# A change to a kernel

A Trainium2 kernel in Tile for eight cores. Each change is traced through the code before it is run; then its result is given, and at the end why.

## The inputs

From the reference program:

~~~python
kernel_name = 'mk_flamingo_gated_d2_seqx_r8_370c61'
~~~

The reference program's inputs, by name, type and shape, before any split over the cores:

~~~text
x: bfloat16 [64, 64, 128]
ctx_1024: bfloat16 [64, 64, 128]
g_xattn: bfloat16 [2]
g_ffn: bfloat16 [2]
L0_xattn_wq_w: bfloat16 [128, 128]
L0_xattn_wq_b: bfloat16 [128]
L0_xattn_wk_w: bfloat16 [128, 128]
L0_xattn_wk_b: bfloat16 [128]
L0_xattn_wv_w: bfloat16 [128, 128]
L0_xattn_wv_b: bfloat16 [128]
L0_xattn_wo_w: bfloat16 [128, 128]
L0_xattn_wo_b: bfloat16 [128]
L0_ffn_Wg: bfloat16 [128, 8]
L0_ffn_W1: bfloat16 [8, 128, 256]
L0_ffn_W2: bfloat16 [8, 128, 256]
L0_ffn_W3: bfloat16 [8, 256, 128]
L1_xattn_w_sim: bfloat16 [384]
L1_xattn_b_sim: bfloat16 [1]
L1_xattn_W_qv: bfloat16 [512, 128]
L1_xattn_b_qv: bfloat16 [128]
L1_ffn_Wg: bfloat16 [8, 128]
L1_ffn_bg: bfloat16 [8]
L1_ffn_W1: bfloat16 [8, 64, 128]
L1_ffn_W2: bfloat16 [8, 128, 64]
~~~

## The kernel

This version passes the check below.

~~~python
import numpy as np
import concourse.tile as tile
from concourse import bass, mybir
BF = mybir.dt.bfloat16
F16 = mybir.dt.float16
F32 = mybir.dt.float32
AF = mybir.ActivationFunctionType
OP = mybir.AluOpType
AX = mybir.AxisListType
PIECES = [(0, 1), (2, 3)]
def input_shard_spec():
    s = (("core_a", "core_b", "hbm"), None, None)
    return {"x": s, "ctx_1024": s}
def _head_masks():
    d = np.arange(128)
    return np.stack([((d % 32) // 8 == j) for j in range(4)], 1).astype(np.float32)
def kernel(tc: tile.TileContext, ins: dict, outs: list) -> None:
    nc = tc.nc
    out = outs[0]
    mask_d = nc.inline_tensor(_head_masks(), name="mask_d")
    with (
        tc.sbuf_pool(name="w", bufs=1) as W,
        tc.sbuf_pool(name="work", bufs=2) as K,
        tc.psum_pool(name="ps", bufs=2) as PS,
    ):
        def wt(shape, dt, name):
            return W.tile(shape, dt, name=name)
        def kt(shape, dt, name, bufs=2):
            return K.tile(shape, dt, name=name, tag=name, bufs=bufs)
        NB = {"S": 3, "t": 2, "m": 2, "y": 1}
        def bank(tag, shape, dt=F32):
            return PS.tile(list(shape), dt, name="ps_" + tag, tag=tag, bufs=NB[tag])
        x_sb = wt([128, 4, 128], BF, "x_sb")
        c_sb = wt([128, 4, 128], BF, "c_sb")
        w4 = [wt([128, 128], BF, "w4_%d" % i) for i in range(4)]
        msk = wt([128, 4], F32, "msk")
        bcol = wt([128, 4], BF, "bcol")
        rows = wt([11, 128], BF, "rows")
        gts = wt([128, 4], BF, "gts")
        bgb = wt([128, 8], BF, "bgb")
        W1 = wt([128, 8, 256], BF, "W1")
        W2 = wt([128, 8, 256], BF, "W2")
        W3 = wt([128, 8, 2, 128], BF, "W3")
        Wg0 = wt([128, 8], BF, "Wg0")
        Wqv = wt([128, 4, 128], BF, "Wqv")
        V1 = wt([128, 4, 128], BF, "V1")
        V2 = wt([128, 8, 64], BF, "V2")
        bqv = wt([128, 128], BF, "bqv")
        xv = ins["x"][:, :, :].rearrange("b t d -> (b t) d").rearrange("(i p) d -> p i d", p=128)
        cv = ins["ctx_1024"][:, :, :].rearrange("b t d -> (b t) d").rearrange("(i p) d -> p i d", p=128)
        L0 = "L0_xattn_"
        nc.sync.dma_start(out=x_sb[:], in_=xv)
        nc.scalar.dma_start(out=w4[0][:], in_=ins[L0 + "wk_w"][:, :])
        nc.sync.dma_start(out=c_sb[:], in_=cv)
        nc.scalar.dma_start(out=w4[2][:], in_=ins[L0 + "wq_w"][:, :])
        with nc.allow_non_contiguous_dma("bias columns"):
            for i, k in enumerate(["wq_b", "wk_b", "wv_b", "wo_b"]):
                eng = nc.sync if i < 2 else nc.scalar
                eng.dma_start(out=bcol[:, i:i + 1], in_=ins[L0 + k][:].unsqueeze(1), allow_slow_non_contiguous=True)
        nc.sync.dma_start(out=msk[:], in_=mask_d[:, :])
        nc.scalar.dma_start(out=w4[1][:], in_=ins[L0 + "wv_w"][:, :])
        nc.scalar.dma_start(out=w4[3][:], in_=ins[L0 + "wo_w"][:, :])
        nc.sync.dma_start(out=gts[:, 0:2], in_=ins["g_xattn"][:].unsqueeze(0).to_broadcast([128, 2]))
        nc.sync.dma_start(out=gts[:, 2:4], in_=ins["g_ffn"][:].unsqueeze(0).to_broadcast([128, 2]))
        nc.sync.dma_start(out=Wg0[:], in_=ins["L0_ffn_Wg"][:, :])
        for q in range(2):
            e = slice(4 * q, 4 * q + 4)
            nc.sync.dma_start(out=W1[:, e, :], in_=ins["L0_ffn_W1"][e].rearrange("e c h -> c e h"))
            nc.sync.dma_start(out=W2[:, e, :], in_=ins["L0_ffn_W2"][e].rearrange("e c h -> c e h"))
            nc.sync.dma_start(out=W3[:, e].rearrange("p e k c -> p (e k) c"),
                              in_=ins["L0_ffn_W3"][e].rearrange("e (k p) c -> p (e k) c", p=128))
        nc.sync.dma_start(out=V1[:], in_=ins["L1_ffn_W1"][:, :, :].rearrange("e r d -> (e r) d").rearrange("(k p) d -> p k d", p=128))
        nc.sync.dma_start(out=V2[:], in_=ins["L1_ffn_W2"][:, :, :].rearrange("e d r -> d e r"))
        nc.sync.dma_start(out=rows[0:3, :], in_=ins["L1_xattn_w_sim"][:].rearrange("(a d) -> a d", d=128))
        nc.sync.dma_start(out=rows[3:11, :], in_=ins["L1_ffn_Wg"][:, :])
        nc.sync.dma_start(out=bqv[:], in_=ins["L1_xattn_b_qv"][:].unsqueeze(0).to_broadcast([128, 128]))
        nc.sync.dma_start(out=bgb[:], in_=ins["L1_ffn_bg"][:].unsqueeze(0).to_broadcast([128, 8]))
        nc.sync.dma_start(out=Wqv[:], in_=ins["L1_xattn_W_qv"][:, :].rearrange("(k p) c -> p k c", p=128))
        def identity(dt, name):
            t = wt([128, 128], dt, name)
            nc.gpsimd.memset(t[:], 0.0)
            nc.gpsimd.affine_select(out=t[:], in_=t[:], compare_op=OP.not_equal, fill=1.0, base=0,
                                    pattern=[[-1, 128]], channel_multiplier=1)
            return t
        idb = identity(BF, "idb")
        idh = identity(F16, "idh")
        mhalf = wt([128, 2], F32, "mhalf")
        nc.gpsimd.memset(mhalf[:], -0.5)
        Vbd = wt([128, 4, 16, 2, 9], BF, "Vbd")
        nc.gpsimd.memset(Vbd[:], 0.0)
        nc.gpsimd.memset(Vbd[0:64, :, :, 0, 8:9], 1.0)
        nc.gpsimd.memset(Vbd[64:128, :, :, 1, 8:9], 1.0)
        idf = identity(F32, "idf")
        onesh = wt([128, 128], F16, "onesh")
        nc.gpsimd.memset(onesh[:], 1.0)
        Abd = wt([128, 4, 128], F16, "Abd")
        nc.gpsimd.memset(Abd[:], 0.0)
        Bbd = wt([128, 4, 2], F16, "Bbd")
        nc.gpsimd.memset(Bbd[:], 0.0)
        tg = wt([128, 4], F32, "tg")
        nc.scalar.activation(tg[:], gts[:], AF.Tanh)
        bc = wt([128, 4], F32, "bc")
        nc.vector.tensor_copy(bc[:], bcol[:])
        wT = [wt([128, 128], BF, "wT_%d" % i) for i in range(4)]
        def wtrans(i, ev):
            p = bank("t", (128, 128), BF)
            nc.tensor.transpose(p[:], w4[i][:], idb[:])
            ev(wT[i][:], p[:])
        cT = wt([128, 512], BF, "cT")
        KT = wt([128, 512], F16, "KT")
        def prep_k():
            wtrans(0, nc.scalar.copy)
            p = bank("t", (128, 512), BF)
            for i in range(4):
                nc.tensor.transpose(p[:, i * 128:(i + 1) * 128], c_sb[:, i, :], idb[:])
            nc.scalar.copy(cT[:], p[:])
            wtrans(2, nc.scalar.copy)
            p = bank("m", (128, 512))
            nc.tensor.matmul(p[:], wT[0][:], cT[:], start=True, stop=True)
            nc.scalar.activation(KT[:], p[:], AF.Identity, bias=bc[:, 1:2])
        def prep_v():
            wtrans(1, nc.scalar.copy)
            wtrans(3, nc.scalar.copy)
            p = bank("m", (128, 4, 16, 8))
            for i in range(4):
                nc.tensor.matmul(p[:, i].rearrange("p h d -> p (h d)"), cT[:, i * 128:(i + 1) * 128], wT[1][:], start=True, stop=True)
            for i in range(4):
                for b in range(2):
                    s = slice(64 * b, 64 * b + 64)
                    nc.scalar.copy(Vbd[s, i, :, b, 0:8], p[s, i])
        xr = wt([128, 4, 128], F32, "xr")
        def prep_xr():
            p = bank("m", (128, 128))
            nc.tensor.matmul(p[:], bcol[:, 2:3].to_broadcast([128, 128]), wT[3][:], start=True, stop=False)
            nc.tensor.matmul(p[:], bcol[:, 3:4].to_broadcast([128, 128]), idb[:], start=False, stop=True)
            t = kt([128, 128], F32, "t_b")
            nc.scalar.activation(t[:], p[:], AF.Copy, scale=tg[:, 0:1])
            for i in range(4):
                nc.gpsimd.tensor_tensor(xr[:, i, :], t[:], x_sb[:, i, :], OP.add)
        def layernorm(src, name, nt):
            st = kt([128, nt, 6], F32, "ln_st")
            mv = kt([128, nt, 2], F32, "ln_mv")
            for i in range(nt):
                nc.vector.bn_stats(st[:, i, :], src[i])
                nc.vector.bn_aggr(mv[:, i, :], st[:, i, :])
            ve = kt([128, nt], F32, "ln_ve")
            nc.vector.tensor_scalar(ve[:], mv[:, :, 1], 1e-5, None, OP.add)
            rs = kt([128, nt], F32, "ln_rs")
            nc.gpsimd.tensor_tensor(rs[:], ve[:], mhalf[:, 0:nt], OP.pow)
            y = kt([128, nt, 128], F16, name)
            for i in range(nt):
                nc.vector.tensor_scalar(y[:, i, :], src[i], mv[:, i, 0:1], rs[:, i:i + 1], OP.subtract, OP.mult)
            return y
        def transposed(y, name, nt, ev):
            p = bank("t", (128, nt * 128), F16)
            for i in range(nt):
                nc.tensor.transpose(p[:, i * 128:(i + 1) * 128], y[:, i, :], idh[:])
            r = kt([128, nt * 128], F16, name)
            ev(r[:], p[:])
            return r, p
        def route(lg, nt):
            t8 = kt([128, nt, 8], F32, "rt_t8")
            for i in range(nt):
                nc.vector.max(t8[:, i, :], lg[:, i, :])
            d = kt([128, nt], F32, "rt_d")
            nc.vector.tensor_tensor(d[:], t8[:, :, 0], t8[:, :, 1], OP.subtract)
            th = kt([128, nt], F32, "rt_th")
            nc.scalar.activation(th[:], d[:], AF.Tanh, scale=0.5)
            a = kt([128, nt, 8], F32, "rt_a")
            b = kt([128, nt, 8], F32, "rt_b")
            sh = [128, nt, 8]
            nc.vector.tensor_tensor(a[:], lg[:], t8[:, :, 1:2].to_broadcast(sh), OP.is_ge)
            nc.vector.tensor_tensor(b[:], lg[:], t8[:, :, 0:1].to_broadcast(sh), OP.is_ge)
            nc.vector.tensor_scalar(a[:], a[:], 0.5, None, OP.mult)
            nc.vector.tensor_tensor(b[:], b[:], a[:], OP.subtract)
            nc.vector.tensor_tensor(b[:], b[:], th[:].unsqueeze(2).to_broadcast(sh), OP.mult)
            C = kt([128, nt, 8], F16, "rt_C")
            nc.vector.tensor_tensor(C[:], a[:], b[:], OP.add)
            return C
        x1 = wt([128, 4, 128], F32, "x1")
        def attn_q(ts):
            nt = len(ts)
            n = nt * 128
            xn = layernorm([x_sb[:, t, :] for t in ts], "xn", nt)
            xT, _ = transposed(xn, "xT", nt, nc.vector.tensor_copy)
            p = bank("m", (128, n))
            nc.tensor.matmul(p[:], wT[2][:], xT[:], start=True, stop=True)
            Q = kt([128, n], F16, "Q")
            nc.scalar.activation(Q[:], p[:], AF.Identity, bias=bc[:, 0:1])
            Qm = kt([128, 4, n], F16, "Qm")
            for j in range(4):
                nc.vector.tensor_scalar(Qm[:, j, :], Q[:], msk[:, j:j + 1], None, OP.mult)
            return Qm
        def attn_s(ts, Qm):
            nt = len(ts)
            Ps = []
            for g in range(4):
                S = bank("S", (128, nt, 256))
                r = slice(32 * g, 32 * g + 32)
                for i, t in enumerate(ts):
                    for b in range(2):
                        nc.tensor.matmul(
                            S[64 * b:64 * b + 64, i, :],
                            KT[r, t * 128 + b * 64:t * 128 + b * 64 + 64],
                            Qm[r, :, i * 128 + b * 64:i * 128 + b * 64 + 64],
                            start=True, stop=True)
                P = kt([128, nt, 256], BF, "P", bufs=8)
                nc.scalar.activation(P[:], S[:], AF.Exp, scale=float(1 / np.sqrt(8.0)))
                Ps.append(P)
            return Ps
        def attn_o(ts, Ps):
            nt = len(ts)
            at = kt([64, 2 * nt, 128], F16, "at")
            for i, t in enumerate(ts):
                O = bank("m", (64, 16, 2, 9))
                for h in range(16):
                    nc.tensor.matmul(O[:, h].rearrange("p b n -> p (b n)"),
                                     Ps[h // 4][:, i, 64 * (h % 4):64 * (h % 4) + 64],
                                     Vbd[:, t, h].rearrange("p b n -> p (b n)"),
                                     start=True, stop=True)
                rs = kt([64, 16, 2], F32, "rs")
                nc.vector.reciprocal(rs[:], O[:, :, :, 8])
                nc.vector.tensor_tensor(
                    at[:, 2 * i:2 * i + 2, :].rearrange("p b (h d) -> p h b d", d=8),
                    O[:, :, :, 0:8], rs[:].unsqueeze(3).to_broadcast([64, 16, 2, 8]), OP.mult)
            p = bank("t", (128, nt * 128), F16)
            for b in range(2 * nt):
                nc.tensor.transpose(p[:, 64 * b:64 * b + 64], at[:, b, :], idh[0:64, 0:64])
            aT = kt([128, nt * 128], F16, "aT")
            nc.scalar.copy(aT[:], p[:])
            p = bank("m", (128, nt, 128))
            for i in range(nt):
                nc.tensor.matmul(p[:, i], aT[:, i * 128:(i + 1) * 128], wT[3][:], start=True, stop=True)
            s = slice(ts[0], ts[0] + nt)
            nc.vector.scalar_tensor_tensor(x1[:, s, :], p[:], tg[:, 0:1], xr[:, s, :], OP.mult, OP.add)
        def ffn0_pre(ts):
            nt = len(ts)
            y = layernorm([x1[:, t, :] for t in ts], "hn", nt)
            hT, _ = transposed(y, "hT", nt, nc.vector.tensor_copy)
            p = bank("m", (128, nt, 8))
            for i in range(nt):
                nc.tensor.matmul(p[:, i], hT[:, i * 128:(i + 1) * 128], Wg0[:], start=True, stop=True)
            lg = kt([128, nt, 8], F32, "lg")
            nc.vector.tensor_copy(lg[:], p[:])
            return hT, route(lg, nt)
        x2 = wt([128, 4, 128], F32, "x2")
        def ffn0(ts, hT, C):
            nt = len(ts)
            n = nt * 128
            eu = 2 // nt
            xc = kt([128, 8, n], F16, "xc")
            cs = kt([128, 8, n], F16, "cs")
            ne = 4 // nt
            for e0 in range(0, 8, ne):
                cb = bank("t", (128, ne, n))
                for k in range(ne):
                    for i in range(nt):
                        nc.tensor.matmul(cb[:, k, i * 128:(i + 1) * 128],
                                         C[:, i, e0 + k:e0 + k + 1].to_broadcast([128, 128]), idh[:],
                                         start=True, stop=True)
                nc.scalar.copy(cs[:, e0:e0 + ne], cb[:])
                for k in range(ne):
                    nc.gpsimd.tensor_tensor(xc[:, e0 + k], hT[:], cs[:, e0 + k], OP.mult)
            y = bank("y", (128, nt, 128))
            for e0 in range(0, 8, eu):
                h = bank("S", (128, eu, 2, n))
                for f in range(eu):
                    for k in range(2):
                        nc.tensor.matmul(h[:, f, k], W1[:, e0 + f, k * 128:(k + 1) * 128], hT[:], start=True, stop=True)
                s = kt([128, eu, 2, n], BF, "s", bufs=4)
                nc.scalar.activation(s[:], h[:], AF.Silu)
                g = bank("S", (128, eu, 2, n))
                for f in range(eu):
                    for k in range(2):
                        nc.tensor.matmul(g[:, f, k], W2[:, e0 + f, k * 128:(k + 1) * 128], xc[:, e0 + f, :], start=True, stop=True)
                m = kt([128, eu, 2, n], BF, "mm", bufs=3)
                nc.vector.tensor_tensor(m[:], s[:], g[:], OP.mult)
                for f in range(eu):
                    e = e0 + f
                    for i in range(nt):
                        for k in range(2):
                            nc.tensor.matmul(y[:, i], m[:, f, k, i * 128:(i + 1) * 128], W3[:, e, k, :],
                                             start=(e == 0 and i == 0 and k == 0), stop=(e == 7 and k == 1),
                                             skip_group_check=True)
            for i, t in enumerate(ts):
                nc.vector.scalar_tensor_tensor(x2[:, t, :], y[:, i], tg[:, 2:3], x1[:, t, :], OP.mult, OP.add)
        V1T = wt([128, 4, 128], BF, "V1T")
        V2T = wt([128, 4, 128], BF, "V2T")
        rcol = wt([128, 11], F32, "rcol")
        rcolb = wt([128, 11], BF, "rcolb")
        tbq = wt([128, 128], F32, "tbq")
        tg2 = wt([128, 1], F32, "tg2")
        bgf = wt([128, 8], F32, "bgf")
        def late_weights():
            p = bank("t", (128, 4, 128), BF)
            for i in range(4):
                nc.tensor.transpose(p[:, i, :], V1[:, i, :], idb[:])
            nc.scalar.copy(V1T[:], p[:])
            p = bank("t", (128, 4, 128), BF)
            for i in range(4):
                nc.tensor.transpose(p[:, i, :], V2[:, 2 * i:2 * i + 2, :].rearrange("p e r -> p (e r)"), idb[:])
            nc.scalar.copy(V2T[:], p[:])
            p = bank("t", (128, 11), BF)
            nc.tensor.transpose(p[:], rows[:], idb[0:11, 0:11])
            nc.scalar.copy(rcol[:], p[:])
            nc.gpsimd.tensor_copy(rcolb[:], rcol[:])
            nc.gpsimd.tensor_scalar(tbq[:], bqv[:], tg[:, 1:2], 1.0, OP.mult, OP.mult)
            nc.gpsimd.tensor_scalar(tg2[:], tg[:, 3:4], 2.0, 1.0, OP.mult, OP.mult)
            nc.gpsimd.tensor_copy(bgf[:], bgb[:])
        x3 = wt([128, 4, 128], F32, "x3")
        def bidaf(ts):
            nt = len(ts)
            n = nt * 128
            xb = kt([128, nt, 128], F32, "xb")
            for i, t in enumerate(ts):
                nc.gpsimd.tensor_tensor(xb[:, i], x2[:, t, :], tbq[:], OP.add)
            en = layernorm([x2[:, t, :] for t in ts], "en", nt)
            eT, pT = transposed(en, "eT", nt, nc.vector.tensor_copy)
            ew = kt([128, n], F16, "ew")
            nc.scalar.activation(ew[:], pT[:], AF.Identity, scale=rcol[:, 2:3], bias=rcol[:, 1:2])
            S = bank("m", (128, nt, 80))
            for i, t in enumerate(ts):
                for b in range(2):
                    col = i * 128 + b * 64
                    nc.tensor.matmul(S[64 * b:64 * b + 64, i, 0:64], ew[:, col:col + 64],
                                     cT[:, t * 128 + b * 64:t * 128 + b * 64 + 64], start=True, stop=True)
                nc.tensor.matmul(S[:, i, 64:65], eT[:, i * 128:(i + 1) * 128], rcolb[:, 0:1], start=True, stop=True)
            nm = kt([128, nt], F32, "nm")
            nc.vector.tensor_reduce(nm[:], S[:, :, 0:64], AX.X, OP.max, negate=True)
            rm = kt([128, nt], F32, "rm")
            nc.vector.tensor_tensor(rm[:], S[:, :, 64], nm[:], OP.subtract)
            sm = kt([128, nt], F32, "sm")
            for i, t in enumerate(ts):
                for b in range(2):
                    s = slice(64 * b, 64 * b + 64)
                    nc.scalar.activation(Abd[s, t, 64 * b:64 * b + 64], S[s, i, 0:64], AF.Exp,
                                         bias=nm[s, i:i + 1], accum_out=sm[s, i:i + 1])
            rc = kt([128, nt], F32, "rc")
            nc.vector.reciprocal(rc[:], sm[:])
            dg = kt([128, nt, 128], F16, "dg")
            p = bank("t", (128, n))
            for i, t in enumerate(ts):
                nc.vector.tensor_scalar(dg[:, i], idh[:], rc[:, i:i + 1], None, OP.mult)
                nc.tensor.matmul(p[:, i * 128:(i + 1) * 128], Abd[:, t], dg[:, i], start=True, stop=True)
            AT = kt([128, n], F16, "AT")
            nc.scalar.copy(AT[:], p[:])
            p = bank("m", (128, n))
            for i, t in enumerate(ts):
                nc.tensor.matmul(p[:, i * 128:(i + 1) * 128], c_sb[:, t, :], AT[:, i * 128:(i + 1) * 128], start=True, stop=True)
            hq = kt([128, n], F16, "hq")
            nc.scalar.copy(hq[:], p[:])
            F2 = kt([128, n], F16, "F2")
            nc.vector.tensor_tensor(F2[:], eT[:], hq[:], OP.mult)
            p = bank("t", (nt, 2, 64))
            nc.tensor.transpose(p[:].rearrange("p b i -> p (b i)"), rm[:], idf[:])
            m2 = kt([nt, 2], F32, "m2")
            nc.vector.reduce_max(m2[:], p[:], AX.X)
            rb = kt([nt, 2, 64], F32, "rb")
            nc.vector.tensor_tensor(rb[:], p[:], m2[:].unsqueeze(2).to_broadcast([nt, 2, 64]), OP.subtract)
            nc.scalar.activation(rb[:], rb[:], AF.Exp)
            p = bank("t", (128, nt))
            nc.tensor.transpose(p[:], rb[:].rearrange("p b i -> p (b i)"), idf[0:nt, 0:nt])
            for b in range(2):
                s = slice(64 * b, 64 * b + 64)
                nc.vector.tensor_copy(Bbd[s, ts[0]:ts[0] + nt, b], p[s, :])
            p = bank("t", (128, 2, nt, 2))
            for i, t in enumerate(ts):
                nc.tensor.matmul(p[:, 0, i], en[:, i, :], Bbd[:, t, :], start=True, stop=True)
                nc.tensor.matmul(p[:, 1, i], onesh[:], Bbd[:, t, :], start=True, stop=True)
            rsum = kt([128, nt, 2], F32, "rsum")
            nc.vector.reciprocal(rsum[:], p[:, 1])
            hc = kt([128, nt, 2], F16, "hc")
            nc.vector.tensor_tensor(hc[:], p[:, 0], rsum[:], OP.mult)
            F3 = kt([128, n], F16, "F3")
            nc.vector.tensor_tensor(F3[:].rearrange("p (b i) -> p b i", i=64), eT[:].rearrange("p (b i) -> p b i", i=64),
                                    hc[:].rearrange("p i b -> p (i b)").unsqueeze(2).to_broadcast([128, 2 * nt, 64]), OP.mult)
            z = bank("m", (128, nt, 128))
            for i in range(nt):
                for k, f in enumerate([eT, hq, F2, F3]):
                    nc.tensor.matmul(z[:, i], f[:, i * 128:(i + 1) * 128], Wqv[:, k, :], start=(k == 0), stop=(k == 3))
            for i, t in enumerate(ts):
                nc.vector.scalar_tensor_tensor(x3[:, t, :], z[:, i], tg[:, 1:2], xb[:, i], OP.mult, OP.add)
        xo = wt([128, 4, 128], BF, "xo")
        def ffn1(ts):
            nt = len(ts)
            n = nt * 128
            nb = 4 // nt
            y = layernorm([x3[:, t, :] for t in ts], "hn4", nt)
            hT, _ = transposed(y, "hT4", nt, nc.vector.tensor_copy)
            p = bank("m", (128, nt, 8))
            for i in range(nt):
                nc.tensor.matmul(p[:, i], hT[:, i * 128:(i + 1) * 128], rcolb[:, 3:11], start=True, stop=True)
            lg = kt([128, nt, 8], F32, "lg")
            nc.vector.tensor_tensor(lg[:], p[:], bgf[:].unsqueeze(1).to_broadcast([128, nt, 8]), OP.add)
            ge = []
            for q in range(0, 4, nb):
                h = bank("S", (128, nb, n))
                for k in range(nb):
                    nc.tensor.matmul(h[:, k], V1T[:, q + k, :], hT[:], start=True, stop=True)
                g = kt([128, nb, n], BF, "ge", bufs=4)
                nc.scalar.activation(g[:], h[:], AF.Gelu)
                ge.append(g)
            C = route(lg, nt)
            yp = bank("y", (128, nt, 128))
            for q in range(0, 4, nb):
                gb = bank("S", (128, nb, n))
                for k in range(nb):
                    e = 2 * (q + k)
                    for i in range(nt):
                        for f in range(2):
                            nc.tensor.matmul(gb[64 * f:64 * f + 64, k, i * 128:(i + 1) * 128],
                                             C[:, i, e + f:e + f + 1].to_broadcast([128, 64]), idh[:],
                                             start=True, stop=True)
                hg = kt([128, nb, n], BF, "hgm")
                nc.vector.tensor_tensor(hg[:], ge[q // nb][:], gb[:], OP.mult)
                for i in range(nt):
                    for k in range(nb):
                        nc.tensor.matmul(yp[:, i], hg[:, k, i * 128:(i + 1) * 128], V2T[:, q + k, :],
                                         start=(q == 0 and i == 0 and k == 0), stop=(q + k == 3),
                                         skip_group_check=True)
            for i, t in enumerate(ts):
                nc.vector.scalar_tensor_tensor(xo[:, t, :], yp[:, i], tg2[:], x3[:, t, :], OP.mult, OP.add)
        prep_k()
        Qs = [attn_q(ts) for ts in PIECES]
        prep_v()
        prep_xr()
        Pp = [attn_s(ts, q) for ts, q in zip(PIECES, Qs)]
        for ts, p in zip(PIECES, Pp):
            attn_o(ts, p)
        late_weights()
        pre = [ffn0_pre(ts) for ts in PIECES]
        for ts, a in zip(PIECES, pre):
            ffn0(ts, *a)
        for ts in PIECES:
            bidaf(ts)
        every = [wt([128, 8, len(ts) * 128], BF, "every%d" % i) for i, ts in enumerate(PIECES)]
        ov = out[:, :, :].rearrange("b t d -> (b t) d").rearrange("(r i p) d -> p r i d", p=128, i=4)
        with tc.collective(replica_groups=[list(range(8))], shared_outs=[e[:] for e in every], sems=len(PIECES)) as cc:
            for k, ts in enumerate(PIECES):
                ffn1(ts)
                nt = len(ts)
                inc = cc.remote_dma_broadcast_einops(
                    every[k][:], xo[:, ts[0]:ts[0] + nt, :].rearrange("p i d -> p (i d)"),
                    remote_sem=cc.sems[k], repeat="R p f -> S p R f")
                cc.wait_inc(cc.sems[k], inc, acquire=[every[k][:]])
                for i, t in enumerate(ts):
                    nc.sync.dma_start(out=ov[:, :, t], in_=every[k][:, :, i * 128:(i + 1) * 128])
~~~

## The check

Each version is built for the chip and then run in the instruction-level simulator with its race detector on. The run must end, and the outputs must be finite and agree with the reference within bounds. A version can fail by a data race, a semaphore race, a deadlock, NaN or inf, wrong values, a read of memory that it has not written, or a refusal by the build. The simulator fills memory that was never written with NaN and refuses most reads of bytes that still belong to an earlier tile. Tile gives a tile its slot at its first write; tiles of one tag take their slots in the order in which the code first writes them, while other ready work may be reordered; a deadlock over slots is found when the kernel is built.

## Change 1, to the kernel above

~~~diff
--- before.py
+++ after.py
@@ -13,7 +13,8 @@
     return {"x": s, "ctx_1024": s}
 def _head_masks():
     d = np.arange(128)
-    return np.stack([((d % 32) // 8 == j) for j in range(4)], 1).astype(np.float32)
+    return np.concatenate([np.stack([((d % 32) // 8 == j) for j in range(4)], 1),
+                           np.stack([(d // 8 == h) for h in range(16)], 1)], 1).astype(np.float32)
 def kernel(tc: tile.TileContext, ins: dict, outs: list) -> None:
     nc = tc.nc
     out = outs[0]
@@ -33,8 +34,8 @@
         x_sb = wt([128, 4, 128], BF, "x_sb")
         c_sb = wt([128, 4, 128], BF, "c_sb")
         w4 = [wt([128, 128], BF, "w4_%d" % i) for i in range(4)]
-        msk = wt([128, 4], F32, "msk")
-        bcol = wt([128, 4], BF, "bcol")
+        msk = wt([128, 20], F32, "msk")
+        brow = wt([4, 128], BF, "brow")
         rows = wt([11, 128], BF, "rows")
         gts = wt([128, 4], BF, "gts")
         bgb = wt([128, 8], BF, "bgb")
@@ -49,20 +50,41 @@
         xv = ins["x"][:, :, :].rearrange("b t d -> (b t) d").rearrange("(i p) d -> p i d", p=128)
         cv = ins["ctx_1024"][:, :, :].rearrange("b t d -> (b t) d").rearrange("(i p) d -> p i d", p=128)
         L0 = "L0_xattn_"
+        def identity(dt, name):
+            t = wt([128, 128], dt, name)
+            nc.gpsimd.memset(t[:], 0.0)
+            nc.gpsimd.affine_select(out=t[:], in_=t[:], compare_op=OP.not_equal, fill=1.0, base=0,
+                                    pattern=[[-1, 128]], channel_multiplier=1)
+            return t
+        idp = wt([128, 64], F16, "idp")
+        warm = wt([128, 512], BF, "warm")
+        nc.vector.memset(warm[:], 0.0)
+        wact = wt([128, 1], F32, "wact")
+        nc.scalar.activation(wact[:], warm[:, 0:1], AF.Exp)
         nc.sync.dma_start(out=x_sb[:], in_=xv)
         nc.scalar.dma_start(out=w4[0][:], in_=ins[L0 + "wk_w"][:, :])
         nc.sync.dma_start(out=c_sb[:], in_=cv)
         nc.scalar.dma_start(out=w4[2][:], in_=ins[L0 + "wq_w"][:, :])
-        with nc.allow_non_contiguous_dma("bias columns"):
-            for i, k in enumerate(["wq_b", "wk_b", "wv_b", "wo_b"]):
-                eng = nc.sync if i < 2 else nc.scalar
-                eng.dma_start(out=bcol[:, i:i + 1], in_=ins[L0 + k][:].unsqueeze(1), allow_slow_non_contiguous=True)
         nc.sync.dma_start(out=msk[:], in_=mask_d[:, :])
+        idb = identity(BF, "idb")
+        for i, k in enumerate(["wk_b", "wq_b", "wv_b", "wo_b"]):
+            (nc.gpsimd if i < 2 else nc.sync).dma_start(out=brow[i:i + 1, :], in_=ins[L0 + k][:].unsqueeze(0))
+        idh = identity(F16, "idh")
+        mhalf = wt([128, 2], F32, "mhalf")
+        nc.gpsimd.memset(mhalf[:], -0.5)
+        Vbd = wt([128, 4, 16, 2, 9], BF, "Vbd")
+        nc.vector.memset(Vbd[:], 0.0)
+        nc.vector.memset(Vbd[0:64, :, :, 0, 8:9], 1.0)
+        nc.vector.memset(Vbd[64:128, :, :, 1, 8:9], 1.0)
+        onesh = wt([128, 128], F16, "onesh")
+        nc.vector.memset(onesh[:], 1.0)
+        Bbd = wt([128, 4, 2], F16, "Bbd")
+        nc.vector.memset(Bbd[:], 0.0)
         nc.scalar.dma_start(out=w4[1][:], in_=ins[L0 + "wv_w"][:, :])
         nc.scalar.dma_start(out=w4[3][:], in_=ins[L0 + "wo_w"][:, :])
+        nc.sync.dma_start(out=Wg0[:], in_=ins["L0_ffn_Wg"][:, :])
         nc.sync.dma_start(out=gts[:, 0:2], in_=ins["g_xattn"][:].unsqueeze(0).to_broadcast([128, 2]))
         nc.sync.dma_start(out=gts[:, 2:4], in_=ins["g_ffn"][:].unsqueeze(0).to_broadcast([128, 2]))
-        nc.sync.dma_start(out=Wg0[:], in_=ins["L0_ffn_Wg"][:, :])
         for q in range(2):
             e = slice(4 * q, 4 * q + 4)
             nc.sync.dma_start(out=W1[:, e, :], in_=ins["L0_ffn_W1"][e].rearrange("e c h -> c e h"))
@@ -76,31 +98,16 @@
         nc.sync.dma_start(out=bqv[:], in_=ins["L1_xattn_b_qv"][:].unsqueeze(0).to_broadcast([128, 128]))
         nc.sync.dma_start(out=bgb[:], in_=ins["L1_ffn_bg"][:].unsqueeze(0).to_broadcast([128, 8]))
         nc.sync.dma_start(out=Wqv[:], in_=ins["L1_xattn_W_qv"][:, :].rearrange("(k p) c -> p k c", p=128))
-        def identity(dt, name):
-            t = wt([128, 128], dt, name)
-            nc.gpsimd.memset(t[:], 0.0)
-            nc.gpsimd.affine_select(out=t[:], in_=t[:], compare_op=OP.not_equal, fill=1.0, base=0,
-                                    pattern=[[-1, 128]], channel_multiplier=1)
-            return t
-        idb = identity(BF, "idb")
-        idh = identity(F16, "idh")
-        mhalf = wt([128, 2], F32, "mhalf")
-        nc.gpsimd.memset(mhalf[:], -0.5)
-        Vbd = wt([128, 4, 16, 2, 9], BF, "Vbd")
-        nc.gpsimd.memset(Vbd[:], 0.0)
-        nc.gpsimd.memset(Vbd[0:64, :, :, 0, 8:9], 1.0)
-        nc.gpsimd.memset(Vbd[64:128, :, :, 1, 8:9], 1.0)
         idf = identity(F32, "idf")
-        onesh = wt([128, 128], F16, "onesh")
-        nc.gpsimd.memset(onesh[:], 1.0)
-        Abd = wt([128, 4, 128], F16, "Abd")
-        nc.gpsimd.memset(Abd[:], 0.0)
-        Bbd = wt([128, 4, 2], F16, "Bbd")
-        nc.gpsimd.memset(Bbd[:], 0.0)
+        for b in range(2):
+            s = slice(64 * b, 64 * b + 64)
+            nc.gpsimd.tensor_copy(idp[s, :], idh[s, s])
+        wp = bank("t", (128, 512))
+        for i in range(8):
+            nc.tensor.matmul(wp[:], warm[:, 0:128], warm[:], start=True, stop=True)
         tg = wt([128, 4], F32, "tg")
-        nc.scalar.activation(tg[:], gts[:], AF.Tanh)
         bc = wt([128, 4], F32, "bc")
-        nc.vector.tensor_copy(bc[:], bcol[:])
+        bcb = wt([128, 4], BF, "bcb")
         wT = [wt([128, 128], BF, "wT_%d" % i) for i in range(4)]
         def wtrans(i, ev):
             p = bank("t", (128, 128), BF)
@@ -110,29 +117,33 @@
         KT = wt([128, 512], F16, "KT")
         def prep_k():
             wtrans(0, nc.scalar.copy)
+            wtrans(2, nc.scalar.copy)
             p = bank("t", (128, 512), BF)
             for i in range(4):
                 nc.tensor.transpose(p[:, i * 128:(i + 1) * 128], c_sb[:, i, :], idb[:])
             nc.scalar.copy(cT[:], p[:])
-            wtrans(2, nc.scalar.copy)
+            p = bank("t", (128, 4), BF)
+            nc.tensor.transpose(p[:], brow[:], idb[0:4, 0:4])
+            nc.vector.tensor_copy(bc[:], p[:])
+            nc.gpsimd.tensor_copy(bcb[:], bc[:])
             p = bank("m", (128, 512))
             nc.tensor.matmul(p[:], wT[0][:], cT[:], start=True, stop=True)
-            nc.scalar.activation(KT[:], p[:], AF.Identity, bias=bc[:, 1:2])
+            nc.scalar.activation(KT[:], p[:], AF.Identity, bias=bc[:, 0:1])
         def prep_v():
-            wtrans(1, nc.scalar.copy)
-            wtrans(3, nc.scalar.copy)
+            wtrans(1, nc.vector.tensor_copy)
+            wtrans(3, nc.vector.tensor_copy)
             p = bank("m", (128, 4, 16, 8))
             for i in range(4):
                 nc.tensor.matmul(p[:, i].rearrange("p h d -> p (h d)"), cT[:, i * 128:(i + 1) * 128], wT[1][:], start=True, stop=True)
-            for i in range(4):
-                for b in range(2):
-                    s = slice(64 * b, 64 * b + 64)
-                    nc.scalar.copy(Vbd[s, i, :, b, 0:8], p[s, i])
+            for b in range(2):
+                s = slice(64 * b, 64 * b + 64)
+                nc.vector.tensor_copy(Vbd[s, :, :, b, 0:8], p[s])
         xr = wt([128, 4, 128], F32, "xr")
         def prep_xr():
+            nc.scalar.activation(tg[:], gts[:], AF.Tanh)
             p = bank("m", (128, 128))
-            nc.tensor.matmul(p[:], bcol[:, 2:3].to_broadcast([128, 128]), wT[3][:], start=True, stop=False)
-            nc.tensor.matmul(p[:], bcol[:, 3:4].to_broadcast([128, 128]), idb[:], start=False, stop=True)
+            nc.tensor.matmul(p[:], bcb[:, 2:3].to_broadcast([128, 128]), wT[3][:], start=True, stop=False)
+            nc.tensor.matmul(p[:], bcb[:, 3:4].to_broadcast([128, 128]), idb[:], start=False, stop=True)
             t = kt([128, 128], F32, "t_b")
             nc.scalar.activation(t[:], p[:], AF.Copy, scale=tg[:, 0:1])
             for i in range(4):
@@ -162,20 +173,18 @@
             t8 = kt([128, nt, 8], F32, "rt_t8")
             for i in range(nt):
                 nc.vector.max(t8[:, i, :], lg[:, i, :])
+            a = kt([128, nt, 8], F32, "rt_a")
+            c = kt([128, nt, 8], F32, "rt_c")
+            sh = [128, nt, 8]
             d = kt([128, nt], F32, "rt_d")
-            nc.vector.tensor_tensor(d[:], t8[:, :, 0], t8[:, :, 1], OP.subtract)
-            th = kt([128, nt], F32, "rt_th")
-            nc.scalar.activation(th[:], d[:], AF.Tanh, scale=0.5)
-            a = kt([128, nt, 8], F32, "rt_a")
-            b = kt([128, nt, 8], F32, "rt_b")
-            sh = [128, nt, 8]
-            nc.vector.tensor_tensor(a[:], lg[:], t8[:, :, 1:2].to_broadcast(sh), OP.is_ge)
-            nc.vector.tensor_tensor(b[:], lg[:], t8[:, :, 0:1].to_broadcast(sh), OP.is_ge)
-            nc.vector.tensor_scalar(a[:], a[:], 0.5, None, OP.mult)
-            nc.vector.tensor_tensor(b[:], b[:], a[:], OP.subtract)
-            nc.vector.tensor_tensor(b[:], b[:], th[:].unsqueeze(2).to_broadcast(sh), OP.mult)
+            nc.vector.tensor_tensor(d[:], t8[:, :, 0], t8[:, :, 1], OP.add)
+            for i in range(nt):
+                nc.vector.tensor_scalar(a[:, i, :], lg[:, i, :], t8[:, i, 1:2], 0.5, OP.is_ge, OP.mult)
+            nc.vector.scalar_tensor_tensor(c[:], d[:].unsqueeze(2).to_broadcast(sh), -0.5, lg[:], OP.mult, OP.add)
+            th = kt([128, nt, 8], F32, "rt_th")
+            nc.scalar.activation(th[:], c[:], AF.Tanh)
             C = kt([128, nt, 8], F16, "rt_C")
-            nc.vector.tensor_tensor(C[:], a[:], b[:], OP.add)
+            nc.vector.scalar_tensor_tensor(C[:], th[:], 1.0, a[:], OP.add, OP.mult)
             return C
         x1 = wt([128, 4, 128], F32, "x1")
         def attn_q(ts):
@@ -186,7 +195,7 @@
             p = bank("m", (128, n))
             nc.tensor.matmul(p[:], wT[2][:], xT[:], start=True, stop=True)
             Q = kt([128, n], F16, "Q")
-            nc.scalar.activation(Q[:], p[:], AF.Identity, bias=bc[:, 0:1])
+            nc.scalar.activation(Q[:], p[:], AF.Identity, bias=bc[:, 1:2])
             Qm = kt([128, 4, n], F16, "Qm")
             for j in range(4):
                 nc.vector.tensor_scalar(Qm[:, j, :], Q[:], msk[:, j:j + 1], None, OP.mult)
@@ -242,39 +251,42 @@
                 nc.tensor.matmul(p[:, i], hT[:, i * 128:(i + 1) * 128], Wg0[:], start=True, stop=True)
             lg = kt([128, nt, 8], F32, "lg")
             nc.vector.tensor_copy(lg[:], p[:])
-            return hT, route(lg, nt)
+            return y, hT, route(lg, nt)
         x2 = wt([128, 4, 128], F32, "x2")
-        def ffn0(ts, hT, C):
+        def ffn0(ts, hn, hT, C):
             nt = len(ts)
             n = nt * 128
+            ne = 4 // nt
             eu = 2 // nt
-            xc = kt([128, 8, n], F16, "xc")
-            cs = kt([128, 8, n], F16, "cs")
-            ne = 4 // nt
-            for e0 in range(0, 8, ne):
-                cb = bank("t", (128, ne, n))
-                for k in range(ne):
-                    for i in range(nt):
-                        nc.tensor.matmul(cb[:, k, i * 128:(i + 1) * 128],
-                                         C[:, i, e0 + k:e0 + k + 1].to_broadcast([128, 128]), idh[:],
-                                         start=True, stop=True)
-                nc.scalar.copy(cs[:, e0:e0 + ne], cb[:])
-                for k in range(ne):
-                    nc.gpsimd.tensor_tensor(xc[:, e0 + k], hT[:], cs[:, e0 + k], OP.mult)
-            y = bank("y", (128, nt, 128))
+            ss = []
             for e0 in range(0, 8, eu):
                 h = bank("S", (128, eu, 2, n))
                 for f in range(eu):
                     for k in range(2):
                         nc.tensor.matmul(h[:, f, k], W1[:, e0 + f, k * 128:(k + 1) * 128], hT[:], start=True, stop=True)
-                s = kt([128, eu, 2, n], BF, "s", bufs=4)
+                s = kt([128, eu, 2, n], BF, "s", bufs=16)
                 nc.scalar.activation(s[:], h[:], AF.Silu)
-                g = bank("S", (128, eu, 2, n))
+                ss.append(s)
+            dgc = kt([128, nt, 8, 128], F16, "dgc")
+            xc = kt([128, 8, n], F16, "xc")
+            for e0 in range(0, 8, ne):
+                for i in range(nt):
+                    nc.gpsimd.tensor_tensor(dgc[:, i, e0:e0 + ne], idh[:].unsqueeze(1).to_broadcast([128, ne, 128]),
+                                            C[:, i, e0:e0 + ne].unsqueeze(2).to_broadcast([128, ne, 128]), OP.mult)
+                cb = bank("t", (128, ne, n))
+                for i in range(nt):
+                    for k in range(ne):
+                        nc.tensor.matmul(cb[:, k, i * 128:(i + 1) * 128], hn[:, i, :], dgc[:, i, e0 + k],
+                                         start=True, stop=True)
+                nc.scalar.copy(xc[:, e0:e0 + ne], cb[:])
+            y = bank("y", (128, nt, 128))
+            for e0 in range(0, 8, eu):
+                g = bank("m", (128, eu, 2, n))
                 for f in range(eu):
                     for k in range(2):
                         nc.tensor.matmul(g[:, f, k], W2[:, e0 + f, k * 128:(k + 1) * 128], xc[:, e0 + f, :], start=True, stop=True)
                 m = kt([128, eu, 2, n], BF, "mm", bufs=3)
-                nc.vector.tensor_tensor(m[:], s[:], g[:], OP.mult)
+                nc.vector.tensor_tensor(m[:], ss[e0 // eu][:], g[:], OP.mult)
                 for f in range(eu):
                     e = e0 + f
                     for i in range(nt):
@@ -330,23 +342,25 @@
             rm = kt([128, nt], F32, "rm")
             nc.vector.tensor_tensor(rm[:], S[:, :, 64], nm[:], OP.subtract)
             sm = kt([128, nt], F32, "sm")
-            for i, t in enumerate(ts):
+            ea = kt([128, nt, 64], F16, "ea")
+            for i, t in enumerate(ts):
+                nc.scalar.activation(ea[:, i], S[:, i, 0:64], AF.Exp, bias=nm[:, i:i + 1], accum_out=sm[:, i:i + 1])
+            rc = kt([128, nt], F32, "rc")
+            nc.vector.reciprocal(rc[:], sm[:])
+            dg = kt([128, nt, 64], F16, "dg")
+            p = bank("t", (128, nt, 64))
+            for i, t in enumerate(ts):
+                nc.vector.tensor_scalar(dg[:, i], idp[:], rc[:, i:i + 1], None, OP.mult)
                 for b in range(2):
                     s = slice(64 * b, 64 * b + 64)
-                    nc.scalar.activation(Abd[s, t, 64 * b:64 * b + 64], S[s, i, 0:64], AF.Exp,
-                                         bias=nm[s, i:i + 1], accum_out=sm[s, i:i + 1])
-            rc = kt([128, nt], F32, "rc")
-            nc.vector.reciprocal(rc[:], sm[:])
-            dg = kt([128, nt, 128], F16, "dg")
-            p = bank("t", (128, n))
-            for i, t in enumerate(ts):
-                nc.vector.tensor_scalar(dg[:, i], idh[:], rc[:, i:i + 1], None, OP.mult)
-                nc.tensor.matmul(p[:, i * 128:(i + 1) * 128], Abd[:, t], dg[:, i], start=True, stop=True)
-            AT = kt([128, n], F16, "AT")
-            nc.scalar.copy(AT[:], p[:])
+                    nc.tensor.matmul(p[s, i], ea[s, i], dg[s, i], start=True, stop=True)
+            AT = kt([128, nt, 64], F16, "AT")
+            nc.vector.tensor_copy(AT[:], p[:])
             p = bank("m", (128, n))
             for i, t in enumerate(ts):
-                nc.tensor.matmul(p[:, i * 128:(i + 1) * 128], c_sb[:, t, :], AT[:, i * 128:(i + 1) * 128], start=True, stop=True)
+                for b in range(2):
+                    s = slice(64 * b, 64 * b + 64)
+                    nc.tensor.matmul(p[:, i * 128 + 64 * b:i * 128 + 64 * b + 64], c_sb[s, t, :], AT[s, i], start=True, stop=True)
             hq = kt([128, n], F16, "hq")
             nc.scalar.copy(hq[:], p[:])
             F2 = kt([128, n], F16, "F2")
@@ -420,24 +434,30 @@
                                          skip_group_check=True)
             for i, t in enumerate(ts):
                 nc.vector.scalar_tensor_tensor(xo[:, t, :], yp[:, i], tg2[:], x3[:, t, :], OP.mult, OP.add)
+        A, B = PIECES
         prep_k()
-        Qs = [attn_q(ts) for ts in PIECES]
+        qa = attn_q(A)
+        pa = attn_s(A, qa)
+        qb = attn_q(B)
         prep_v()
         prep_xr()
-        Pp = [attn_s(ts, q) for ts, q in zip(PIECES, Qs)]
-        for ts, p in zip(PIECES, Pp):
-            attn_o(ts, p)
+        attn_o(A, pa)
+        pb = attn_s(B, qb)
+        fa = ffn0_pre(A)
+        attn_o(B, pb)
         late_weights()
-        pre = [ffn0_pre(ts) for ts in PIECES]
-        for ts, a in zip(PIECES, pre):
-            ffn0(ts, *a)
-        for ts in PIECES:
-            bidaf(ts)
+        ffn0(A, *fa)
+        fb = ffn0_pre(B)
+        ffn0(B, *fb)
+        bidaf(A)
+        ffn1(A)
+        bidaf(B)
         every = [wt([128, 8, len(ts) * 128], BF, "every%d" % i) for i, ts in enumerate(PIECES)]
         ov = out[:, :, :].rearrange("b t d -> (b t) d").rearrange("(r i p) d -> p r i d", p=128, i=4)
         with tc.collective(replica_groups=[list(range(8))], shared_outs=[e[:] for e in every], sems=len(PIECES)) as cc:
             for k, ts in enumerate(PIECES):
-                ffn1(ts)
+                if k:
+                    ffn1(ts)
                 nt = len(ts)
                 inc = cc.remote_dma_broadcast_einops(
                     every[k][:], xo[:, ts[0]:ts[0] + nt, :].rearrange("p i d -> p (i d)"),
~~~

### Trace

1. The hunks, in order.
   - `_head_masks` grows to 20 columns, and `msk` becomes [128, 20].
   - `bcol` becomes `brow` [4, 128], loaded by four row DMAs in the order wk, wq, wv, wo.
   - Constants move earlier. `idp`, `warm` and `wact` are new, several memsets move to VectorE, and `Abd` goes.
   - Eight warm matmuls write `wp` (tag `t`), and `bcb` is new.
   - `prep_k`, `prep_v` and `prep_xr` get a bias transpose, VectorE copies and a moved `tg`.
   - `route` is rewritten around a tanh of centred logits.
   - `attn_q` takes bias column 1.
   - `ffn0` gets 16 `s` slots, a new `dgc`, `g` moved to tag `m`, and no `cs`.
   - `bidaf` gets 64-row matmuls through `ea`, `dg` and `AT`.
   - The stages are interleaved, and `ffn1(A)` leaves the collective.

2. Masks and biases. Columns 0..3 of the concatenated array are the old ones, and `attn_q` reads only `msk[:, j:j + 1]` for j = 0..3. The transpose of `brow` with `idb[0:4, 0:4]` gives [128, 4] with columns wk, wq, wv, wo. K uses `bc[:, 0:1]`, Q uses `bc[:, 1:2]`, and `prep_xr` uses columns 2 and 3. The columns agree. All four rows of `brow` are written by DMA before the transpose, which Tile makes wait for them.

3. Warm-up. `wp` is [128, 512] fp32, exactly one 2 KiB bank, never read. Tag `t` has two slots, so the sequence is wp 0, wT0 1, wT2 0, cT 1, bias 0. Could `wp` hold slot 0 forever? Its accessors are only eight matmuls on memset data, so its release follows them. PSUM stays at 3 + 2 + 2 + 1 = 8 banks.

4. `prep_v`. `Vbd[s, :, :, b, 0:8]` is [64, 4, 16, 8], and so is `p[s]`. Start partitions are 0 or 64 on both sides. The ones in column 8 come from memsets and are not overwritten. `tg` is written in `prep_xr` before its first read there, `scale=tg[:, 0:1]`.

5. `route`. Take the top logits t0, t1. `d` is t0 + t1 and `c` is lg − d/2, so the top expert has c = (t0 − t1)/2 and the second has its negative. `a` is 0.5 for these two and 0 for the others. `(th + 1) * a` gives 0.5(1 ± tanh((t0 − t1)/2)), which is the old result. The others become 0. The operands are SBUF fp32 with stride-0 broadcasts.

6. `ffn0`. For nt = 2: n = 256, ne = 2, eu = 1. The eight h banks rotate over three S slots, each freed by its Silu. The `s` tiles need 8 per piece, 16 in all, which `bufs=16` holds. They are 1024 B each.
   `dgc[:, i, e]` is diag(C[:, i, e]). With `hn[:, i, :]` stationary, out[c, q] = hn[q, c]·C[q], which is the scaled transpose wanted. `cb` is 2 × 256 × 4 = 2048 B, one bank. For e0 = 0, 2, 4, 6 the writes fill all eight experts of `xc` before the W2 matmuls.
   `g` is also 2048 B in one of two `m` slots, freed by the `mm` multiply. `y` is one bank: the first write sets `start` at e = 0, i = 0, k = 0, and the i = 1 columns find cleared bits and overwrite. GpSimd touches only SBUF here.

7. Order and slots. `hn` and `hT` have two tiles, one per piece. `rt_C` gets its third tile in `ffn1(A)`, after `ffn0(A)` has read the first. Tag `y` is used by ffn0(A), ffn0(B), ffn1(A), ffn1(B), each drained before the next first write. `ffn1(A)` writes `xo[:, 0:2]` before the collective sends it. The first collective trip skips `ffn1` by `if k:`, and the second runs it for B. No slot cycle appears.

8. `bidaf`, softmax part. `ea[:, i]` is [128, 64] with a per-partition bias and sum, equal to the earlier diagonal blocks. `idp` holds a 64 × 64 identity in each half. Then `nc.tensor.matmul(p[s, i], ea[s, i], dg[s, i], ...)`: b = 0 reads rows 0-63 and writes partitions 0-63; b = 1 reads rows 64-127 and writes partitions 64-127. These are different row tiles in one bank but in different quadrants. The Trainium skill's PSUM page quotes the vendor as forbidding different row tiles on one bank at once, while its measured error is per bank × quadrant. This pair is therefore doubtful but not settled.

9. `bidaf`, next matmul. `p = bank("m", (128, n))` is 1024 B in one bank. The loop issues `matmul(p[:, i * 128 + 64 * b:...], c_sb[s, t, :], AT[s, i])`.
   - i = 0, b = 0: K rows 0-63, M = 128, output partitions 0-127, columns 0-63.
   - i = 0, b = 1: K rows 64-127, output partitions 0-127, columns 64-127 of the same bank.
   - i = 1, b = 0 and b = 1: rows 0-63 then 64-127, columns 128-191 and 192-255.
   The values are right: context^T times the normalised weights, per batch. Can the first two run together? Their row groups are disjoint, and both read an `AT` written by one VectorE copy, so one wait frees both.

10. What orders them? The TensorE page says matmuls start and end in program order, but matmuls on different row groups run concurrently, a few ns apart. The PSUM page states that two TensorE writes from different row tiles of one tiling mode into one bank × quadrant raise `PSUM_COLLISION`, and measured it at 4 or more fp32 columns. Here there are 64 columns and all four quadrants are shared. Tile gives two TensorE instructions queue order only, and no semaphore sits between adjacent trips. Disjoint columns do not help, since the conflict is by bank.

11. Did the passing code already mix row tiles in a bank? Its version of this matmul used `c_sb[:, t, :]` with all 128 rows. `attn_s` uses one 32-row group `r` per S tile, and a fresh tile for each g. The `at` transposes all use rows 0-63. The conflict is thus new with this change. It recurs in `bidaf(B)`.

12. Weighing. Layout, routing, slots and first writes all hold. The 64-row matmuls into one `m` bank have no ordering beyond the queue, on every schedule. The forecast is a PSUM bank conflict between matmuls of different row tiles, met in `bidaf(A)`: at the `c_sb[s, t, :]` matmuls if not already at the `ea[s, i]` ones. The remaining doubt is whether the detector models row-tile concurrency.

Verdict before the run: it fails with a data race (chance of passing: 27 in 100).

### Result

The version failed with a data race.

~~~text
concourse.bass_interp.WorkerRaceCondition: Worker process crashed during simulation: 1 (exit code 1), 2 (exit code 1), 3 (exit code 1), 4 (exit code 1), 5 (exit code 1), 6 (exit code 1), 7 (exit code 1), 8 (exit code 1)
Worker 1 raised bass_rust.PsumBankConflict: PSUM bank conflict (core 0): PE WRITE(ps_m_908) and the earlier PE WRITE(ps_m_908) both use PSUM bank 3, partitions 0-31, and nothing orders them: the earlier instruction is PE instruction #657 and engine PE is only synchronized with PE instructions through #655. PSUM collision: two Tensor Engine matmuls from different row tiles (stationary operands at SBUF partitions 0 and 64, tiling mode 64x128) write the same PSUM bank quadrant (partitions 0-127 and 0-127) without ordering. The PE array runs different row tiles of one tiling mode concurrently; on  [cut]
Prior Instruction I-909 :  PE Matmult wait:S[DVE_88]>=112 out=[dt.float32@ps_m_908_set:[[256, 128], [1, 64]]] in=[dt.float16@AT_906_set:[[128, 64], [1, 64]], dt.bfloat16@c_sb_104_set:[[512, 64], [1, 128]]] start_tensor_calc=True stop_tensor_calc=True tile_size=(64, 128) tile_position=(0, 0) ldweights=False  layer=timed_kernel
Current Instruction I-910 :  PE Matmult out=[dt.float32@ps_m_908_set+64:[[256, 128], [1, 64]]] in=[dt.float16@AT_906_set+8192:[[128, 64], [1, 64]], dt.bfloat16@c_sb_104_set+32768:[[512, 64], [1, 128]]] start_tensor_calc=True stop_tensor_calc=True tile_size=(64, 128) tile_position=(64, 0) ldweights=False  layer=timed_kernel
Prior Instruction Traceback:
File "kernel.py", line 452, in kernel
bidaf(A)
File "kernel.py", line 363, in bidaf
nc.tensor.matmul(p[:, i * 128 + 64 * b:i * 128 + 64 * b + 64], c_sb[s, t, :], AT[s, i], start=True, stop=True)
~~~

## Trying a fix

Steps 9 and 10 found this: I-909 and I-910 are the `c_sb[s, t, :]` matmuls with b = 0 and b = 1, row tiles 0 and 64, both writing bank 3, partitions 0-127. A repair must give each row tile its own bank.

~~~diff
--- before.py
+++ after.py
@@ -357,11 +357,13 @@
             AT = kt([128, nt, 64], F16, "AT")
             nc.vector.tensor_copy(AT[:], p[:])
-            p = bank("m", (128, n))
+            ph = [bank("m", (128, nt, 64)) for b in range(2)]
             for i, t in enumerate(ts):
                 for b in range(2):
                     s = slice(64 * b, 64 * b + 64)
-                    nc.tensor.matmul(p[:, i * 128 + 64 * b:i * 128 + 64 * b + 64], c_sb[s, t, :], AT[s, i], start=True, stop=True)
+                    nc.tensor.matmul(ph[b][:, i], c_sb[s, t, :], AT[s, i], start=True, stop=True)
             hq = kt([128, n], F16, "hq")
-            nc.scalar.copy(hq[:], p[:])
+            hv = hq[:].rearrange("p (i b q) -> p i b q", b=2, q=64)
+            for b in range(2):
+                nc.scalar.copy(hv[:, :, b], ph[b][:])
             F2 = kt([128, n], F16, "F2")
             nc.vector.tensor_tensor(F2[:], eT[:], hq[:], OP.mult)
~~~

Each `ph` tile is written from one row tile only, and two live tiles never share a bank. Both slots of `m` are now needed at once: `S` is last read by the `ea` activations, and `z` waits for a copy, so no cycle forms and PSUM stays at eight banks. The view restores the column order i, b, q. The main risk is a fault later in `bidaf`, `ffn1` or the collective that the stop at I-910 hid; the traced arithmetic speaks against one. Chance of passing: 87 in 100.

The patched version passed the check.

The run confirms that one bank per row tile clears the conflict and that no fault behind it fails the check; it was not on a chip. The patch cures the fault: both 64-row halves stay, with no added wait between them. It gives up one evacuation copy for two, and holds both `m` slots where one served. The `ea[s, i]` matmuls still put two row tiles in one `t` bank, in different quadrants. The sentence above that a repair must give each row tile its own bank is too strict: ordering the two writes, or contracting all 128 rows as before the change, would also remove the conflict.

## Why change 1 failed

The rule is in the Trainium skill's PSUM page: two TensorE writes from different row tiles may not hit one bank × quadrant at the same time. Before the change, `c_sb[:, t, :]` contracted all 128 rows, so a single row tile wrote the bank.

A chip would be harmed too: that page measured error 1004 at 4 or more fp32 columns per matmul, and these have 64.

The trace in hindsight. The forecast was right. Steps 9 and 10 decided it, and step 11 holds: the original matmul used `c_sb[:, t, :]`, all 128 rows.

Step 8's doubt about `p[s, i], ea[s, i], dg[s, i]` is settled for the checker: those matmuls come earlier in `bidaf`, are not reported, and stay unchanged in the patched version, which passed. Whether a chip accepts them is not run; the page's vendor quote speaks of the bank, its measurement of the quadrant. Step 12's doubt about the detector is settled: it models row tiles. Step 11's recurrence in `bidaf(B)` was not reached by the failing run, and the patch, made inside `bidaf`, mends both calls.

To carry over. When a matmul's contraction is split into partition halves, check whether the halves write the same PSUM bank and quadrants: different row tiles run concurrently, and neither queue order nor disjoint columns separates them.
